# Setup phase: value evacuation split between the Vector and Scalar engines, with value, weight and input-load steps rescheduled

A Trainium2 kernel in raw Bass, reviewed for correctness before it was run.

## The reference

~~~python
import numpy as np
import jax
import jax.numpy as jnp
def _softmax(x, axis=-1):
    return jax.nn.softmax(x, axis=axis)
def _gelu(x):
    return jax.nn.gelu(x, approximate=True)
def _silu(x):
    return jax.nn.silu(x)
def _sigmoid(x):
    return jax.nn.sigmoid(x)
def _layernorm(x, axis=-1, eps=1e-05):
    m = jnp.mean(x, axis=axis, keepdims=True)
    v = jnp.var(x, axis=axis, keepdims=True)
    return (x - m) / jnp.sqrt(v + eps)
def _scatter_add(tgt, idx, src, axis=0):
    return tgt.at[idx].add(src)
def _segment_sum(src, seg, n):
    return jax.ops.segment_sum(src, seg, n)
kernel_name = 'mk_xattn_seq_d1_seqx_r2_ee4a18'
def setup_inputs(seed: int=0):
    np.random.seed(seed)
    _w = jnp.asarray
    def _rec_inputs():
        import jax
        import jax.numpy as jnp
        _rk = jax.random.key(seed)
        x = 7.22e-05 + 1 * jax.random.normal(jax.random.fold_in(_rk, 1), (32, 512, 512), jnp.float32)
        _lenS = 512 - jax.random.randint(jax.random.fold_in(_rk, 7), (32,), 0, max(1, 512 // 4) + 1, jnp.int32)
        _lenS2 = 77 - jax.random.randint(jax.random.fold_in(_rk, 8), (32,), 0, max(1, 77 // 4) + 1, jnp.int32)
        _ctx_1024P = jax.random.normal(jax.random.fold_in(_rk, 11), (32, 16, 512), jnp.float32)
        _ctx_1024c = jax.random.dirichlet(jax.random.fold_in(_rk, 511), 0.3 * jnp.ones((16,), jnp.float32), (32, 77))
        _ctx_1024t = jnp.einsum('bsk,bkd->bsd', _ctx_1024c, _ctx_1024P)
        _ctx_1024t = _ctx_1024t * jax.lax.rsqrt(jnp.mean(jnp.square(_ctx_1024t)) + 1e-12) * 0.953939
        ctx_1024 = 4.13588e-05 + 0.999923 * (_ctx_1024t + 0.3 * jax.random.normal(jax.random.fold_in(_rk, 611), (32, 77, 512), jnp.float32))
        return (x, ctx_1024)
    x, ctx_1024 = _rec_inputs()
    def _L0_xattn_setup():
        import jax, jax.numpy as jnp
        import numpy as np
        EPS = 1e-06
        ROPE_BASE = 10000.0
        def rmsnorm(x, w):
            return x * jax.lax.rsqrt(jnp.mean(x * x, axis=-1, keepdims=True) + EPS) * w
        def rope(t, offset, head_dim):
            T = t.shape[1]
            half = head_dim // 2
            inv_freq = 1.0 / ROPE_BASE ** (jnp.arange(0, half, dtype=jnp.float32) / half)
            pos = jnp.arange(T, dtype=jnp.float32) + offset
            ang = pos[:, None] * inv_freq[None, :]
            cos = jnp.concatenate([jnp.cos(ang), jnp.cos(ang)], axis=-1)[None, :, None, :]
            sin = jnp.concatenate([jnp.sin(ang), jnp.sin(ang)], axis=-1)[None, :, None, :]
            t1, t2 = (t[..., :half], t[..., half:])
            rot = jnp.concatenate([-t2, t1], axis=-1)
            return t * cos + rot * sin
        key = jax.random.key(seed)
        ks = jax.random.split(key, 6)
        B, Td, Te, d = (4, 1024, 1024, 512)
        s = 1.0 / np.sqrt(d)
        return {'x': jax.random.normal(ks[0], (B, Td, d), jnp.float32), 'encoder_out': jax.random.normal(ks[1], (B, Te, d), jnp.float32), 'norm_w': jnp.ones((d,), jnp.float32), 'Wq': jax.random.normal(ks[2], (d, d), jnp.float32) * s, 'Wkv': jax.random.normal(ks[3], (2 * d, d), jnp.float32) * s, 'Wo': jax.random.normal(ks[4], (d, d), jnp.float32) * s, 'decoder_offset': 0}
    _L0_xattn_all = _L0_xattn_setup()
    _L0_xattn_in = {k: v for k, v in _L0_xattn_all.items() if k in ('norm_w', 'Wq', 'Wkv', 'Wo')}
    del _L0_xattn_all
    return {'x': x, 'ctx_1024': ctx_1024, 'L0_xattn_norm_w': _L0_xattn_in['norm_w'], 'L0_xattn_Wq': _L0_xattn_in['Wq'], 'L0_xattn_Wkv': _L0_xattn_in['Wkv'], 'L0_xattn_Wo': _L0_xattn_in['Wo']}
def reference(x, ctx_1024, L0_xattn_norm_w, L0_xattn_Wq, L0_xattn_Wkv, L0_xattn_Wo):
    import jax
    import jax.numpy as jnp
    def _L0_xattn_ref(x, encoder_out, norm_w, Wq, Wkv, Wo, decoder_offset):
        import jax, jax.numpy as jnp
        import numpy as np
        EPS = 1e-06
        ROPE_BASE = 10000.0
        def rmsnorm(x, w):
            return x * jax.lax.rsqrt(jnp.mean(x * x, axis=-1, keepdims=True) + EPS) * w
        def rope(t, offset, head_dim):
            T = t.shape[1]
            half = head_dim // 2
            inv_freq = 1.0 / ROPE_BASE ** (jnp.arange(0, half, dtype=jnp.float32) / half)
            pos = jnp.arange(T, dtype=jnp.float32) + offset
            ang = pos[:, None] * inv_freq[None, :]
            cos = jnp.concatenate([jnp.cos(ang), jnp.cos(ang)], axis=-1)[None, :, None, :]
            sin = jnp.concatenate([jnp.sin(ang), jnp.sin(ang)], axis=-1)[None, :, None, :]
            t1, t2 = (t[..., :half], t[..., half:])
            rot = jnp.concatenate([-t2, t1], axis=-1)
            return t * cos + rot * sin
        B, Td, d = x.shape
        Te = encoder_out.shape[1]
        H = 16
        D = d // H
        residual = x
        h = rmsnorm(x, norm_w)
        q = (h @ Wq.T).reshape(B, Td, H, D)
        kv = (encoder_out @ Wkv.T).reshape(B, Te, 2, H, D)
        k, v = (kv[:, :, 0], kv[:, :, 1])
        q = rope(q, decoder_offset, D)
        k = rope(k, 0, D)
        scale = 1.0 / np.sqrt(D)
        scores = jnp.einsum('bqhd,bkhd->bhqk', q, k) * scale
        attn = jax.nn.softmax(scores, axis=-1)
        out = jnp.einsum('bhqk,bkhd->bqhd', attn, v).reshape(B, Td, d)
        out = out @ Wo.T
        return residual + out
    x = _L0_xattn_ref(x, ctx_1024, L0_xattn_norm_w, L0_xattn_Wq, L0_xattn_Wkv, L0_xattn_Wo, 0)
    return x
_drawn_inputs = setup_inputs
def setup_inputs(seed=0):
    import zlib
    import numpy as np
    out = dict(_drawn_inputs(seed))
    spreads = {'L0_xattn_norm_w': (1.0, 0.2)}
    factors = {}
    for name, (base, spread) in spreads.items():
        noise = np.random.default_rng([zlib.crc32(name.encode()), seed]).standard_normal(out[name].shape)
        drawn = base * np.exp(spread * noise) if base else spread * noise
        out[name] = jnp.asarray(drawn.astype(out[name].dtype))
    for name, factor in factors.items():
        out[name] = (out[name] * factor).astype(out[name].dtype)
    return out
~~~

## The kernel before

This version passed the check below.

Parts that the change does not touch are left out, as marked.

~~~python
from contextlib import ExitStack
import concourse.bass as bass
from concourse import mybir
F32 = mybir.dt.float32
F16 = mybir.dt.float16
ALU = mybir.AluOpType
ACT = mybir.ActivationFunctionType
AX = mybir.AxisListType
ABSMAX = bass.bass_isa.ReduceOp.absmax
P = 128
B, T, D = 32, 512, 512
S = 77
H, HD = 16, 32
KT = D // P
TT = T // P
G = H * HD // P
J = P // HD
UNITS = B * G
NTOK = B * S
CT = (NTOK + P - 1) // P
KCHUNK = (T // S) * S
EPS = 1e-6
TINY = 1e-30
W_TOP = 64.0
H_GAIN = 64.0
Q_TOP = 0.125
Q_GAIN = Q_TOP / (W_TOP * H_GAIN)
K_TOP = 8.0
O_TOP = 256.0
STACK = 3 * HD + 2
FIRST, LAST = -3, B + 2
LOOP_FROM, LOOP_TO = 4, B - 4
LO_V = 1
SWAP = [(d + HD // 2) % HD for d in range(HD)]
C_ID, C_COSQ, C_SINQ = 0, P, P + T
C_COSK, C_SINK = P + 2 * T, P + 2 * T + S
C_END = P + 2 * T + 2 * S
def shape_constants():
# ... lines 39 to 53 left out
    return c
def wait_from_first(eng, sem, value):
    if not isinstance(value, int) or value > 0:
        eng.wait_ge(sem, value)
class Slot:
    def __init__(self, pair, parity, g, steady):
# ... lines 60 to 71 left out
class Input:
    def __init__(self, nc, ctx, x, ident):
        sb = lambda name, shape, dt=F32: ctx.enter_context(nc.sbuf_tensor(name, shape, dt))
        sem = lambda name: ctx.enter_context(nc.semaphore(name))
# ... lines 76 to 94 left out
    def square(self, act, t):
# ... lines 96 to 99 left out
        wait_from_first(act, self.rstd_b, t.s + 6)
        self.nc.scalar.activation(self.junk[:, :], self.x_in[:, par, j, :], ACT.Square, scale=D ** -0.5 / H_GAIN,
                                  accum_out=self.sumsq[:, j:j + 1]).then_inc(self.squared, 1)
    def root(self, pool, t):
# ... lines 104 to 111 left out
    def normalise(self, act, t):
        b, half, par, j = t.unit(-8)
        act.wait_ge(self.rstd_b, t.s + 9)
        if j == 0:
            wait_from_first(act, self.turned, 4 * (b - 2) + 4)
        self.nc.scalar.activation(self.x_norm[:, par, j, :], self.x_in[:, par, j, :], ACT.Copy,
                                  scale=self.rstd[:, j:j + 1]).then_inc(self.normed, 1)
    def turn(self, pe, t, bank):
        b, half, par = t.batch(1)
        for j in range(TT):
            mm = self.nc.tensor.transpose(bank[:, j * P:(j + 1) * P],
                                          self.x_norm[:, par, j, t.g * P:(t.g + 1) * P], self.ident)
        mm.then_inc(self.turned, 1)
    def high(self, act, t, bank):
        b, half, par = t.batch(1)
        act.wait_ge(self.turned, t.s + 5)
        self.nc.scalar.activation(self.h_t[:, par, 0, t.g, :], bank[:, :], ACT.Copy).then_inc(self.h_hi, 1)
    def low(self, dve, t, bank):
        b, half, par = t.batch(1)
        dve.wait_ge(self.h_hi, t.s + 5)
        self.nc.vector.tensor_tensor(self.h_t[:, par, 1, t.g, :], bank[:, :], self.h_t[:, par, 0, t.g, :],
                                     ALU.subtract).then_inc(self.h_lo, 1)
def setup_block(nc, sb_keep, inp, x_ctx, norm_w, w_q, w_kv, w_o, consts_in, k_hi_dram, k_lo_dram, v_dram):
    consts, wq, wo, scales = sb_keep
    ident = consts[:, C_ID:C_ID + P]
    V, K, Q, O = range(4)
    mats = [w_kv[D:2 * D, :], w_kv[0:D, :], w_q, w_o]
    chunks = [(c, min(KCHUNK, NTOK - c)) for c in range(0, NTOK, KCHUNK)]
    k_items = [(q, m) for q in range(len(chunks)) for m in range(G)]
    NK = len(k_items)
    fill = [Slot(i // 2, i % 2, g, False) for i in range(FIRST, 0) for g in range(G)]
    LATE = 8
    CRING, NRING = 5, 3
    BANKS, DIAGS = 3, 4
    def tokens(t):
        return min(P, NTOK - t * P)
    order = [("square", 0), ("norm", 0), ("gain", V), ("turn", "c", 0, 0), ("square", 1), ("norm", 1), ("turn", "c", 1, 0)]
    order += [("turn", "w", V, k) for k in range(KT)] + [("square", 2), ("norm", 2), ("square", 3), ("gain", K)]
    beside = {t: [("turn", "w", K, t)] for t in range(KT)}
    for n in range(2 * KT):
        beside.setdefault(1 + n, []).append(("w_square", *divmod(n, KT)))
    for q, (c, cols) in enumerate(chunks):
        beside.setdefault(min((c + cols + P - 1) // P, CT - 1), []).append(("table", q))
    for t in range(CT):
        if t + 4 < CT:
            order.append(("square", t + 4))
        if t + 3 < CT:
            order.append(("norm", t + 3))
        if t < CT - LATE:
            order.append(("value", t))
        if t + 2 < CT:
            order.append(("turn", "c", t + 2, 0))
        order.append(("spread", t))
        order += beside.get(t, [])
    order.append(("scales",))
    late = {1: [("gain", Q)], 8: [("gain", O), ("undo",)]}
    for m, first in ((Q, 3), (O, 10)):
        for k in range(KT):
            late.setdefault(first + k, []).append(("turn", "w", m, k))
    for n in range(LATE):
        late.setdefault(NK - 1 - 3 * (LATE - 1 - n), []).append(("value", CT - LATE + n))
    for n in range(NK):
        order.append(("key", n))
        order += [("fill", fill[f]) for f in range(n * len(fill) // (NK - G), (n + 1) * len(fill) // (NK - G)) if f < len(fill)]
        order += late.get(n, [])
    turns = [step for step in order if step[0] == "turn"]
    number = {step: z for z, step in enumerate(turns)}
    with ExitStack() as ctx:
        sb = lambda name, shape, dt=F32: ctx.enter_context(nc.sbuf_tensor(name, shape, dt))
        sem = lambda name: ctx.enter_context(nc.semaphore(name))
        ps = lambda name, shape: ctx.enter_context(nc.psum_tensor(name, shape, F32))
        w_nat = sb("w_nat", [P, 2, KT, D])
        kv_t = sb("kv_t", [P, 2, 2, KT, D], F16)
        w_col = sb("w_col", [P, KT])
        q_col = sb("q_col", [P, KT])
        c_nat = sb("c_nat", [P, CRING, D])
        c_norm = sb("c_norm", [P, NRING, D])
        c_t = sb("c_t", [P, 2, KT, NTOK], F16)
        c_mean = sb("c_mean", [P, CT])
        c_floor = sb("c_floor", [P, CT])
        c_scale = sb("c_scale", [P, CT])
        c_size = sb("c_size", [P, CT])
        c_diag = sb("c_diag", [P, DIAGS, P])
        n_row = sb("n_row", [P, NTOK])
        n_sin = sb("n_sin", [P, NTOK])
        v_row = sb("v_row", [P, 2, D])
        swapped = sb("k_swapped", [P, 2, KCHUNK])
        cos_part = sb("k_cos_part", [P, 2, KCHUNK])
# ... lines 200 to 210 left out
        inv = sb("inv", [P, 4])
        gain = sb("gain", [P, 4])
        bound2 = sb("bound2", [P, 2])
        root = sb("root", [P, 2])
# ... lines 215 to 257 left out
        block = ctx.enter_context(nc.Block())
        def size(n):
            return chunks[k_items[n][0]][1]
        def key_sum(eng, do, n):
            eng.wait_ge(k_read, n + 1)
            eng.wait_ge(k_sin, n + 1)
            if n >= 2:
                eng.wait_ge(k_lo, n - 1)
            if n >= 1:
                eng.wait_ge(k_full, n)
            do.tensor_tensor(k_rot[:, n % 2, 0:size(n)], cos_part[:, n % 2, 0:size(n)],
                             sin_part[:, n % 2, 0:size(n)], ALU.add).then_inc(k_full, 1)
        @block.sync
        def _(sp):
            def load_w(m):
                if m >= 2:
                    sp.wait_ge(turned, number["turn", "w", m - 2, KT - 1] + 1)
                    sp.wait_ge(w_squared, 2 * KT)
                    sp.wait_ge(gained, m - 1)
                sp.dma_start(w_nat[:, m % 2, :, :], mats[m].rearrange("(t p) d -> p t d", p=P)).then_inc(w_in[m % 2], 16)
            def load_c(t):
                n = tokens(t)
                if t >= CRING:
                    sp.wait_ge(c_normed, t - CRING + 1)
                sp.dma_start(c_nat[0:n, t % CRING, :], x_ctx[t * P:t * P + n, :]).then_inc(c_in[t % CRING], 16)
            load_c(0)
            sp.dma_start(consts[:, C_ID:C_ID + P], consts_in[:, C_ID:C_ID + P]).then_inc(ident_in, 16)
            load_w(V)
            for t in range(1, 4):
                load_c(t)
            load_w(K)
            sp.dma_start(w_col[:, :], norm_w.rearrange("(k p) -> p k", p=P), allow_slow_non_contiguous=True).then_inc(col_in, 16)
            for t in range(4, CT):
                load_c(t)
                if t == CRING:
                    sp.dma_start(consts[:, P:C_END], consts_in[:, P:C_END]).then_inc(const_in, 16)
            for b, m in enumerate((Q, O)):
                sp.dma_start(inp.x_in[:, b, :, :], inp.x_load[b]).then_inc(inp.x_got[b], 16)
                load_w(m)
            def store_keys(n):
                q, m = k_items[n]
                c, cols = chunks[q]
                rows = slice(m * P, (m + 1) * P)
                sp.wait_ge(k_hi, n + 1)
                sp.dma_start(k_hi_dram[rows, c:c + cols], k_part[:, n % 2, 0, 0:cols]).then_inc(k_out[n % 2], 16)
                sp.wait_ge(k_lo, n + 1)
                sp.dma_start(k_lo_dram[rows, c:c + cols], k_part[:, n % 2, 1, 0:cols]).then_inc(k_out[n % 2], 16)
            for step in order:
                if step[0] == "key" and step[1] >= 2:
                    store_keys(step[1] - 2)
                elif step[0] == "fill" and step[1].i == -1 and step[1].g == 0:
                    sp.wait_ge(inp.normed, TT)
                    sp.dma_start(inp.x_in[:, 0, :, :], inp.x_load[2]).then_inc(inp.x_got[0], 16)
            store_keys(NK - 2)
            store_keys(NK - 1)
            for n in range(2):
                sp.wait_ge(k_out[n], 32 * ((NK + 1 - n) // 2))
                sp.wait_ge(v_out[n], 16 * ((CT + 1 - n) // 2))
        @block.tensor
        def _(pe):
            pe.wait_ge(ident_in, 16)
            pe.wait_ge(set_ready, 6)
            for step in order:
                if step[0] == "turn":
                    z = number[step]
                    if z >= BANKS:
                        pe.wait_ge(lo_done, z - BANKS + 1)
                    _, what, m, k = step
                    if what == "w":
                        pe.wait_ge(w_in[m % 2], 16 * (m // 2 + 1))
                        for t in range(KT):
                            mm = nc.tensor.transpose(tp[:, z % BANKS, t * P:(t + 1) * P],
                                                     w_nat[:, m % 2, t, k * P:(k + 1) * P], ident)
                    else:
                        t, n = m, tokens(m)
                        pe.wait_ge(c_normed, t + 1)
                        for k in range(KT):
                            mm = nc.tensor.transpose(tp[:, z % BANKS, k * P:k * P + n],
                                                     c_norm[0:n, t % NRING, k * P:(k + 1) * P], ident[0:n, 0:n])
                    mm.then_inc(turned, 1)
                elif step[0] == "spread":
                    t, n = step[1], tokens(step[1])
                    pe.wait_ge(c_diagonal, t + 1)
                    wait_from_first(pe, n_copied, t)
                    nc.tensor.matmul(hp[:, 0:n], ones[0:n, :], c_diag[0:n, t % DIAGS, 0:n],
                                     start=True, stop=True).then_inc(n_spread, 1)
                elif step[0] == "value":
                    t, rows = step[1], tokens(step[1])
                    last = max(number["turn", "c", t, 0], number["turn", "w", V, KT - 1])
                    pe.wait_ge(lo_done, last + 1)
                    if t >= 2:
                        pe.wait_ge(v_copied, t - 1)
                    for k in range(KT):
                        for h, w in ((0, 0), (0, 1), (1, 0)):
                            mm = nc.tensor.matmul(vp[0:rows, t % 2, :], c_t[:, h, k, t * P:t * P + rows],
                                                  kv_t[:, V, w, k, :], start=(k == 0 and h == 0 and w == 0),
                                                  stop=(k == KT - 1 and h == 1))
                    mm.then_inc(v_done, 1)
                elif step[0] == "key":
                    n = step[1]
                    q, m = k_items[n]
                    c, cols = chunks[q]
                    if n == 0:
                        pe.wait_ge(lo_done, number["turn", "c", CT - 1, 0] + 1)
                    if n >= 2:
                        pe.wait_ge(k_read, n - 1)
                    for k in range(KT):
                        for w, h in ((0, 0), (0, 1), (1, 0)):
                            mm = nc.tensor.matmul(kp[:, n % 2, 0:cols], kv_t[:, K, w, k, m * P:(m + 1) * P],
                                                  c_t[:, h, k, c:c + cols], start=(k == 0 and h == 0 and w == 0),
                                                  stop=(k == KT - 1 and w == 1))
                    mm.then_inc(k_done, 1)
                elif step[0] == "fill" and step[1].batch_ok(1):
                    t = step[1]
                    if t.g == 0:
                        pe.wait_ge(inp.normed, TT)
                        pe.wait_ge(n_copied, CT)
                    wait_from_first(pe, inp.h_lo, t.s + 4)
                    inp.turn(pe, t, hp)
        def item(step):
            z = number[step]
            _, what, m, k = step
            src = tp[:, z % BANKS, :]
            if what == "c":
                n = tokens(m)
                src = src.rearrange("p (k n) -> p k n", k=KT)[:, :, 0:n]
                return src, [c_t[:, part, :, m * P:m * P + n] for part in range(2)], None
            dst = [(kv_t[:, m, part, k, :] if m in (V, K) else (wq, wo)[m - Q][:, part, k, :]) for part in range(2)]
            return src, dst, (q_col[:, k:k + 1] if m == Q else gain[:, m:m + 1])
        @block.scalar
        def _(act):
            taken = []
            def square(sem, rows, src, dst, scale):
                if taken:
                    act.wait_ge(taken[-1], taken.count(taken[-1]))
                nc.scalar.activation(s_junk[0:rows, :], src, ACT.Square, scale=scale, accum_out=dst).then_inc(sem, 1)
                taken.append(sem)
            def key_high(n):
                act.wait_ge(scaled, 1)
                act.wait_ge(k_full, n + 1)
                if n >= 2:
                    act.wait_ge(k_out[n % 2], 32 * (n // 2))
                nc.scalar.activation(k_part[:, n % 2, 0, 0:size(n)], k_rot[:, n % 2, 0:size(n)], ACT.Copy,
                                     scale=k_gain[:, :]).then_inc(k_hi, 1)
            act.wait_ge(set_ready, 6)
            for step in order:
                if step[0] == "square":
                    t, n = step[1], tokens(step[1])
                    act.wait_ge(c_in[t % CRING], 16 * (t // CRING + 1))
                    square(c_squared, n, c_nat[0:n, t % CRING, :], c_mean[0:n, t:t + 1], D ** -0.5 / H_GAIN)
                elif step[0] == "turn":
                    src, dst, scale = item(step)
                    act.wait_ge(turned, number[step] + 1)
                    if step[1] == "w":
                        act.wait_ge(gained, step[2] + 1)
                    nc.scalar.activation(dst[0], src, ACT.Copy, scale=1.0 if scale is None else scale).then_inc(hi_done, 1)
                elif step[0] == "w_square":
                    _, m, t = step
                    act.wait_ge(w_in[m % 2], 16)
                    square(w_squared, P, w_nat[:, m, t, :], w_square[:, m * KT + t:m * KT + t + 1], D ** -0.5)
                elif step[0] == "spread":
                    t, n = step[1], tokens(step[1])
                    act.wait_ge(n_spread, t + 1)
                    nc.scalar.activation(n_row[:, t * P:t * P + n], hp[:, 0:n], ACT.Copy).then_inc(n_copied, 1)
                elif step[0] == "value":
                    t, rows = step[1], tokens(step[1])
                    act.wait_ge(v_done, t + 1)
                    act.wait_ge(c_sized, t + 1)
                    if t >= 2:
                        act.wait_ge(v_out[t % 2], 16 * (t // 2))
                    nc.scalar.activation(v_row[0:rows, t % 2, :], vp[0:rows, t % 2, :], ACT.Copy,
                                         scale=c_size[0:rows, t:t + 1]).then_inc(v_copied, 1)
                    act.wait_ge(v_copied, t + 1)
                    act.dma_start(v_dram[t * P:t * P + rows, :], v_row[0:rows, t % 2, :]).then_inc(v_out[t % 2], 16)
                elif step[0] == "key" and step[1] >= 1:
                    key_high(step[1] - 1)
                elif step[0] == "fill":
                    t = step[1]
                    if t.has(-9):
                        inp.square(act, t)
                    if t.batch_ok(1):
                        inp.high(act, t, hp)
                    if t.has(-8):
                        inp.normalise(act, t)
            key_high(NK - 1)
        @block.gpsimd
        def _(pool):
            nc.gpsimd.memset(tiny[:, :], TINY).then_inc(set_ready, 1)
            nc.gpsimd.memset(inp.minus_half[:, :], -0.5).then_inc(set_ready, 1)
            nc.gpsimd.memset(inp.scaled_eps[:, :], EPS / (H_GAIN * H_GAIN)).then_inc(set_ready, 1)
            nc.gpsimd.memset(halves[:, :], 0.5).then_inc(set_ready, 1)
            nc.gpsimd.memset(c_floor[:, CT - 1:CT], 0.0).then_inc(set_ready, 1)
            pool.wait_ge(set_ready, 6)
            reduced = 0
            for step in order:
                if step[0] == "square":
                    t, n = step[1], tokens(step[1])
                    pool.wait_ge(c_squared, t + 1)
                    nc.gpsimd.tensor_tensor(c_floor[0:n, t:t + 1], c_mean[0:n, t:t + 1], tiny[0:n, :],
                                            ALU.add).then_inc(c_floored, 1)
                    pool.wait_ge(c_floored, t + 1)
                    nc.gpsimd.tensor_tensor(c_scale[0:n, t:t + 1], c_floor[0:n, t:t + 1], inp.minus_half[0:n, :],
                                            ALU.pow).then_inc(c_rooted, 1)
                elif step[0] == "gain":
                    m = step[1]
                    pool.wait_ge(top_in, m + 1 + (m >= Q))
                    if m == Q:
                        nc.gpsimd.partition_all_reduce(top_all[:, 4:5], tops[:, 4:5], P, ABSMAX).then_inc(top_out, 1)
                    nc.gpsimd.partition_all_reduce(top_all[:, m:m + 1], tops[:, m:m + 1], P, ABSMAX).then_inc(top_out, 1)
                elif step[0] == "scales":
                    pool.wait_ge(row_top_in, 3)
                    nc.gpsimd.partition_all_reduce(top_all[:, 5:8], tops[:, 5:8], P, ABSMAX).then_inc(row_top_out, 1)
                    pool.wait_ge(bounded2, 1)
                    nc.gpsimd.tensor_tensor(root[:, :], bound2[:, :], halves[:, :], ALU.pow).then_inc(rooted, 1)
                elif step[0] == "key":
                    n = step[1]
                    q, m = k_items[n]
# ... lines 475 to 479 left out
                    nc.gpsimd.tensor_tensor(sin_part[:, n % 2, 0:size(n)], swapped[:, n % 2, 0:size(n)],
                                            n_sin[:, c:c + cols], ALU.mult).then_inc(k_sin, 1)
                    if n % 3 < 2:
                        key_sum(pool, nc.gpsimd, n)
# ... lines 484 to 486 left out
        def _(dve):
# ... lines 488 to 492 left out
            def key_low(n):
                dve.wait_ge(k_hi, n + 1)
                nc.vector.scalar_tensor_tensor(out=k_part[:, n % 2, 1, 0:size(n)], in0=k_rot[:, n % 2, 0:size(n)],
                                               scalar=k_gain[:, :], in1=k_part[:, n % 2, 0, 0:size(n)],
                                               op0=ALU.mult, op1=ALU.subtract).then_inc(k_lo, 1)
            nc.vector.memset(ones[:, :], 1.0).then_inc(set_ready, 1)
            dve.wait_ge(ident_in, 16)
            for step in order:
                if step[0] == "turn":
                    src, dst, scale = item(step)
                    dve.wait_ge(hi_done, number[step] + 1)
                    if scale is None:
                        nc.vector.tensor_tensor(dst[1], src, dst[0], ALU.subtract).then_inc(lo_done, 1)
                    else:
                        nc.vector.scalar_tensor_tensor(out=dst[1], in0=src, scalar=scale, in1=dst[0],
                                                       op0=ALU.mult, op1=ALU.subtract).then_inc(lo_done, 1)
                elif step[0] == "gain":
                    m = step[1]
                    if m == Q:
# ... lines 512 to 518 left out
                    link(nc.vector.tensor_scalar(w_top[:, m:m + 1], top_all[:, m:m + 1],
                                                 top_all[:, 4:5] if m == Q else 1.0, TINY, ALU.mult, ALU.max))
                    link(nc.vector.reciprocal(inv[:, m:m + 1], w_top[:, m:m + 1]))
                    last = nc.vector.tensor_scalar(gain[:, m:m + 1], inv[:, m:m + 1], W_TOP, None, ALU.mult)
                    if m == Q:
                        link(last)
                        last = nc.vector.tensor_scalar(q_col[:, :], w_col[:, :], gain[:, m:m + 1], None, ALU.mult)
                    last.then_inc(gained, 1)
                elif step[0] == "norm":
                    t, n = step[1], tokens(step[1])
                    dve.wait_ge(c_rooted, t + 1)
                    if t >= NRING:
                        dve.wait_ge(turned, number["turn", "c", t - NRING, 0] + 1)
                    nc.vector.tensor_scalar(c_norm[0:n, t % NRING, :], c_nat[0:n, t % CRING, :], c_scale[0:n, t:t + 1], None,
                                            ALU.mult).then_inc(c_normed, 1)
                    nc.vector.reciprocal(c_size[0:n, t:t + 1], c_scale[0:n, t:t + 1]).then_inc(c_sized, 1)
                    dve.wait_ge(c_sized, t + 1)
                    if t >= DIAGS:
                        dve.wait_ge(n_spread, t - DIAGS + 1)
                    nc.vector.tensor_scalar(c_diag[0:n, t % DIAGS, :], ident[0:n, :], c_size[0:n, t:t + 1], None,
                                            ALU.mult).then_inc(c_diagonal, 1)
                elif step[0] == "table":
                    q = step[1]
                    c, cols = chunks[q]
                    dve.wait_ge(const_in, 16)
                    dve.wait_ge(n_copied, (c + cols + P - 1) // P)
                    n_chunk, sin_chunk = (a[:, c:c + cols].rearrange("p (b s) -> p b s", s=S) for a in (n_row, n_sin))
                    cos_k, sin_k = (consts[:, col:col + S].unsqueeze(1).to_broadcast([P, cols // S, S])
                                    for col in (C_COSK, C_SINK))
                    nc.vector.tensor_tensor(sin_chunk, n_chunk, sin_k, ALU.mult).then_inc(sined, 1)
                    dve.wait_ge(sined, q + 1)
                    nc.vector.tensor_tensor(n_chunk, n_chunk, cos_k, ALU.mult).then_inc(tabled, 1)
                elif step[0] == "scales":
                    dve.wait_ge(w_squared, 2 * KT)
                    for m in (V, K):
                        nc.vector.tensor_reduce(tops[:, 5 + m:6 + m], w_square[:, m * KT:(m + 1) * KT],
                                                AX.X, ALU.max).then_inc(row_top_in, 1)
                    dve.wait_ge(c_floored, CT)
                    nc.vector.tensor_reduce(tops[:, 7:8], c_floor[:, :], AX.X, ALU.max).then_inc(row_top_in, 1)
                    dve.wait_ge(row_top_out, 1)
                    nc.vector.tensor_scalar(bound2[:, :], top_all[:, 5:7], top_all[:, 7:8], TINY,
                                            ALU.mult, ALU.max).then_inc(bounded2, 1)
                    dve.wait_ge(rooted, 1)
                    link(nc.vector.scalar_tensor_tensor(out=bound[:, :], in0=root[:, :], scalar=D * H_GAIN, in1=gain[:, 0:2],
                                                        op0=ALU.mult, op1=ALU.mult))
                    link(nc.vector.reciprocal(bound_inv[:, :], bound[:, :]))
                    nc.vector.tensor_scalar(scales[:, 1:2], bound_inv[:, V:V + 1], O_TOP, None, ALU.mult)
                    nc.vector.tensor_scalar(k_gain[:, :], bound_inv[:, K:K + 1], K_TOP, None, ALU.mult).then_inc(scaled, 1)
                elif step[0] == "undo":
                    nc.vector.tensor_scalar(product[:, 0:1], w_top[:, Q:Q + 1], w_top[:, K:K + 1],
                                            HD ** -0.5 / (Q_TOP * K_TOP * W_TOP), ALU.mult, ALU.mult)
                    link(nc.vector.tensor_scalar(product[:, 1:2], w_top[:, O:O + 1], w_top[:, V:V + 1],
                                                 1.0 / (W_TOP * W_TOP * O_TOP), ALU.mult, ALU.mult))
                    nc.vector.tensor_tensor(scales[:, 0:1], product[:, 0:1], bound[:, K:K + 1], ALU.mult)
                    nc.vector.tensor_tensor(scales[:, 2:3], product[:, 1:2], bound[:, V:V + 1], ALU.mult)
                elif step[0] == "key":
                    n = step[1]
                    q, m = k_items[n]
# ... lines 577 to 579 left out
                    if n >= 2:
                        dve.wait_ge(k_sin, n - 1)
                        dve.wait_ge(k_full, n - 1)
                    nc.vector.tensor_tensor(cos_part[:, n % 2, 0:size(n)], kp[:, n % 2, 0:size(n)],
                                            n_row[:, c:c + cols], ALU.mult)
                    nc.vector.stream_shuffle(swapped[:, n % 2, 0:size(n)], kp[:, n % 2, 0:size(n)], SWAP).then_inc(k_read, 1)
                    if n >= 1:
                        if n % 3 == 0:
# ... lines 588 to 594 left out
def attention_block(nc, sb_keep, inp, x, out, k_hi_dram, k_lo_dram, v_dram):
# ... lines 596 to 606 left out
    READY = 3
    with ExitStack() as ctx:
        sb = lambda name, shape, dt=F32: ctx.enter_context(nc.sbuf_tensor(name, shape, dt))
        ps = lambda name, shape: ctx.enter_context(nc.psum_tensor(name, shape, F32))
        sem = lambda name: ctx.enter_context(nc.semaphore(name))
# ... lines 612 to 636 left out
        SPARE = 4
        PROJECT = 10
# ... lines 639 to 667 left out
        block = ctx.enter_context(nc.Block())
        def run(eng, body):
            for i in range(LOOP_FROM):
                for g in range(G):
# ... lines 672 to 680 left out
        def _(sp):
# ... lines 682 to 690 left out
            def slot(t):
# ... lines 692 to 715 left out
                if g == 0 and t.batch_ok(0):
# ... lines 717 to 722 left out
                    for part, src in enumerate((k_hi_heads, k_hi_heads, k_lo_heads)):
                        sp.dma_start(k_stack[part * HD:(part + 1) * HD, par, :, :], src[b]).then_inc(k_got[par], 16)
                if g == 2 and t.batch_ok(1):
                    b, half, par = t.batch(1)
# ... lines 727 to 729 left out
                if g % 2 == 0 and t.has(2):
# ... lines 731 to 734 left out
                    for j in range(J):
                        rows = slice(j * HD, (j + 1) * HD)
                        for part, src in enumerate((0, 1, 0)):
                            sp.dma_start(q_stack[part * HD:(part + 1) * HD, h:h + 2, j, :],
                                         q_part[rows, h:h + 2, src, :]).then_inc(stacked[h // 2], 16)
            run(sp, slot)
            for j in range(TT):
                sp.wait_ge(stored[j], 16 * B)
        @block.tensor
        def _(pe):
            def slot(t):
                i, s, g = t.i, t.s, t.g
                if t.has(4):
# ... lines 748 to 750 left out
                    if h == 0:
                        pe.wait_ge(k_got[par], 16 * 3 * (half + 1))
                    pe.wait_ge(max_red, s - 1 if t.steady else min(s - 1, UNITS))
                    if not t.steady:
                        wait_from_first(pe, exped, s - 4)
# ... lines 756 to 859 left out
        def _(act):
            def slot(t):
                i, s, g = t.i, t.s, t.g
                if t.has(2):
                    act.wait_ge(max_t, s - 1)
                    wait_from_first(act, max_stacked[g], 32 * i)
                    nc.scalar.activation(max_row[:, g % 2, :], max_bank(t, 1)[0:2 * J, 0:T], ACT.Copy).then_inc(max_rows, 1)
                if t.has(1):
                    b, half, par, h = t.unit(1)
                    act.wait_ge(q_full, s)
                    wait_from_first(act, stacked[h // 2], 16 * 3 * J * b)
                    nc.scalar.activation(q_part[:, h, 0, :], q_rot[:, :], ACT.Copy).then_inc(q_hi, 1)
                if t.has(4):
                    act.wait_ge(scored, s - 3)
                    wait_from_first(act, p_lo_v, s - 5)
                    wait_from_first(act, p_lo_p, s - 5)
                    nc.scalar.activation(probs[:, g % 2, :, :], score_ps[0:S, :, :], ACT.Exp,
                                         scale=exp_scale[0:S, :]).then_inc(exped, 1)
                if t.has(-9):
                    inp.square(act, t)
                if t.has(6):
                    b, half, par, h = t.unit(6)
                    act.wait_ge(o_turned, s - 5)
                    wait_from_first(act, projected, 4 * (b - 2) + 4)
                    nc.scalar.activation(o_part[:, par, 0, h, :], b_ps[:, :], ACT.Copy).then_inc(o_hi, 1)
                if t.has(4):
                    act.wait_ge(exped, s - 3)
                    wait_from_first(act, valued, s - 5)
                    nc.scalar.activation(p_part[:, g % 2, 0, :, :], probs[:, g % 2, :, :], ACT.Copy).then_inc(p_hi, 1)
                if g == 2 and t.batch_ok(0):
                    b, half, par = t.batch(0)
                    act.wait_ge(v_got[par], 16 * (half + 1))
                    wait_from_first(act, valued, 4 * (b - 2) + 4)
                    nc.scalar.activation(v_part[:, par, :, 0:HD], v_sb[:, par, :].rearrange("s (h d) -> s h d", d=HD),
                                         ACT.Copy, scale=v_gain[0:S, :]).then_inc(v_hi, 1)
                if t.batch_ok(1):
                    inp.high(act, t, turn_bank(t))
# ... lines 897 to 900 left out
        def _(pool):
# ... lines 902 to 904 left out
            def slot(t):
# ... lines 906 to 913 left out
                if t.has(0):
                    pool.wait_ge(q_read, s + 1)
                    wait_from_first(pool, q_full, s)
                    nc.gpsimd.tensor_tensor(sin_part[:, :], swapped[:, :], sin_q, ALU.mult).then_inc(q_sin, 1)
                if t.has(4):
                    pool.wait_ge(p_hi, s - 3)
# ... lines 920 to 923 left out
        def _(dve):
            nc.vector.memset(k_diag[:, :, :, :], 0.0).then_inc(zeroed, 1)
            nc.vector.tensor_copy(ident16[:, :], ident).then_inc(ready, 1)
            def slot(t):
# ... lines 928 to 933 left out
                def output():
                    if t.has(11):
# ... lines 936 to 938 left out
                        nc.vector.scalar_tensor_tensor(out=res[:, j, :], in0=projection_bank(t, 1)[:, :], scalar=out_scale, in1=res[:, j, :],
                                                       op0=ALU.mult, op1=ALU.add).then_inc(added, 1)
                def divide():
                    if t.has(6):
# ... lines 943 to 948 left out
                        nc.vector.tensor_tensor(
                            o_norm[:, :, :].rearrange("p (b q) (j c) -> p b (q j) c", b=2, c=HD), o_heads[:, :, :, 0:HD],
                            recip[:, :].rearrange("p (b n) -> p b n", b=2).unsqueeze(3).to_broadcast([P, 2, TT * J // 2, HD]),
                            ALU.mult).then_inc(o_full, 1)
                for stage in (output, divide) if t.steady or s <= UNITS + 1 else (divide, output):
                    stage()
# ... lines 955 to 981 left out
                if g == 2 and t.batch_ok(0):
                    b, half, par = t.batch(0)
                    dve.wait_ge(v_hi, b + 1)
                    nc.vector.scalar_tensor_tensor(
                        out=v_part[:, par, :, HD + 1:2 * HD + 1], in0=v_sb[:, par, :].rearrange("s (h d) -> s h d", d=HD),
                        scalar=v_gain[0:S, :], in1=v_part[:, par, :, 0:HD], op0=ALU.mult, op1=ALU.subtract).then_inc(v_lo, 1)
                if t.batch_ok(1):
                    inp.low(dve, t, turn_bank(t))
            run(dve, slot)
def cross_attention(nc, x, ctx_in, norm_w, w_q, w_kv, w_o, consts_in, out):
    with ExitStack() as ctx:
        sb = lambda name, shape, dt: ctx.enter_context(nc.sbuf_tensor(name, shape, dt))
        k_hi_dram = nc.dram_tensor("k_hi_dram", [D, NTOK], F16, kind="Internal").ap()
        k_lo_dram = nc.dram_tensor("k_lo_dram", [D, NTOK], F16, kind="Internal").ap()
        v_dram = nc.dram_tensor("v_dram", [NTOK, D], F32, kind="Internal").ap()
# ... lines 997 to 1006 left out
def kernel(x, ctx_1024, L0_xattn_norm_w, L0_xattn_Wq, L0_xattn_Wkv, L0_xattn_Wo):
# ... lines 1008 to 1017 left out
    aps = [nc.dram_tensor(name, a.shape, mybir.dt.from_np(a.dtype), kind="ExternalInput").ap()
           for name, a in arrays.items()]
    out = nc.dram_tensor("out", (B, T, D), F32, kind="ExternalOutput").ap()
# ... lines 1021 to 1023 left out
~~~

## The change

The change balances the setup phase by moving the scaled copy of the early value tiles out of PSUM from ScalarE to VectorE, while ScalarE keeps the nine late tiles and issues every store. Early value tiles are spread evenly over the context-tile loop, and late ones evenly over the key loop. The Q and O weight loads and the second x load move into the key loop, so that the O load and the second x load no longer compete with the context loads, and the Q and O gain and transpose steps move later to match.

~~~diff
--- before.py
+++ after.py
@@ -139,9 +139,9 @@
     chunks = [(c, min(KCHUNK, NTOK - c)) for c in range(0, NTOK, KCHUNK)]
     k_items = [(q, m) for q in range(len(chunks)) for m in range(G)]
     NK = len(k_items)
     fill = [Slot(i // 2, i % 2, g, False) for i in range(FIRST, 0) for g in range(G)]
-    LATE = 8
+    LATE = 9
     CRING, NRING = 5, 3
     BANKS, DIAGS = 3, 4
     def tokens(t):
         return min(P, NTOK - t * P)
@@ -156,21 +156,20 @@
         if t + 4 < CT:
             order.append(("square", t + 4))
         if t + 3 < CT:
             order.append(("norm", t + 3))
-        if t < CT - LATE:
-            order.append(("value", t))
+        order += [("value", n) for n in range(CT - LATE) if (n + 1) * CT // (CT - LATE) - 1 == t]
         if t + 2 < CT:
             order.append(("turn", "c", t + 2, 0))
         order.append(("spread", t))
         order += beside.get(t, [])
     order.append(("scales",))
-    late = {1: [("gain", Q)], 8: [("gain", O), ("undo",)]}
-    for m, first in ((Q, 3), (O, 10)):
+    late = {4: [("gain", Q)], 10: [("gain", O), ("undo",)]}
+    for m, first in ((Q, 6), (O, 12)):
         for k in range(KT):
             late.setdefault(first + k, []).append(("turn", "w", m, k))
     for n in range(LATE):
-        late.setdefault(NK - 1 - 3 * (LATE - 1 - n), []).append(("value", CT - LATE + n))
+        late.setdefault((n + 1) * NK // LATE - 1, []).append(("value", CT - LATE + n))
     for n in range(NK):
         order.append(("key", n))
         order += [("fill", fill[f]) for f in range(n * len(fill) // (NK - G), (n + 1) * len(fill) // (NK - G)) if f < len(fill)]
         order += late.get(n, [])
@@ -290,11 +289,11 @@
             for t in range(4, CT):
                 load_c(t)
                 if t == CRING:
                     sp.dma_start(consts[:, P:C_END], consts_in[:, P:C_END]).then_inc(const_in, 16)
-            for b, m in enumerate((Q, O)):
+            def load_x(b):
                 sp.dma_start(inp.x_in[:, b, :, :], inp.x_load[b]).then_inc(inp.x_got[b], 16)
-                load_w(m)
+            load_x(0)
             def store_keys(n):
                 q, m = k_items[n]
                 c, cols = chunks[q]
                 rows = slice(m * P, (m + 1) * P)
@@ -302,10 +301,17 @@
                 sp.dma_start(k_hi_dram[rows, c:c + cols], k_part[:, n % 2, 0, 0:cols]).then_inc(k_out[n % 2], 16)
                 sp.wait_ge(k_lo, n + 1)
                 sp.dma_start(k_lo_dram[rows, c:c + cols], k_part[:, n % 2, 1, 0:cols]).then_inc(k_out[n % 2], 16)
             for step in order:
-                if step[0] == "key" and step[1] >= 2:
-                    store_keys(step[1] - 2)
+                if step[0] == "key":
+                    if step[1] >= 2:
+                        store_keys(step[1] - 2)
+                    if step[1] == 0:
+                        load_w(Q)
+                    elif step[1] == 3:
+                        load_x(1)
+                    elif step[1] == 5:
+                        load_w(O)
                 elif step[0] == "fill" and step[1].i == -1 and step[1].g == 0:
                     sp.wait_ge(inp.normed, TT)
                     sp.dma_start(inp.x_in[:, 0, :, :], inp.x_load[2]).then_inc(inp.x_got[0], 16)
             store_keys(NK - 2)
@@ -383,8 +389,21 @@
                 src = src.rearrange("p (k n) -> p k n", k=KT)[:, :, 0:n]
                 return src, [c_t[:, part, :, m * P:m * P + n] for part in range(2)], None
             dst = [(kv_t[:, m, part, k, :] if m in (V, K) else (wq, wo)[m - Q][:, part, k, :]) for part in range(2)]
             return src, dst, (q_col[:, k:k + 1] if m == Q else gain[:, m:m + 1])
+        def value_out(eng, t):
+            rows = tokens(t)
+            eng.wait_ge(v_done, t + 1)
+            eng.wait_ge(c_sized, t + 1)
+            if t >= 1:
+                eng.wait_ge(v_copied, t)
+            if t >= 2:
+                eng.wait_ge(v_out[t % 2], 16 * (t // 2))
+            dst, src, size = v_row[0:rows, t % 2, :], vp[0:rows, t % 2, :], c_size[0:rows, t:t + 1]
+            if t < CT - LATE:
+                nc.vector.tensor_scalar(dst, src, size, None, ALU.mult).then_inc(v_copied, 1)
+            else:
+                nc.scalar.activation(dst, src, ACT.Copy, scale=size).then_inc(v_copied, 1)
         @block.scalar
         def _(act):
             taken = []
             def square(sem, rows, src, dst, scale):
@@ -398,8 +417,11 @@
                 if n >= 2:
                     act.wait_ge(k_out[n % 2], 32 * (n // 2))
                 nc.scalar.activation(k_part[:, n % 2, 0, 0:size(n)], k_rot[:, n % 2, 0:size(n)], ACT.Copy,
                                      scale=k_gain[:, :]).then_inc(k_hi, 1)
+            def store_value(t):
+                act.wait_ge(v_copied, t + 1)
+                act.dma_start(v_dram[t * P:t * P + tokens(t), :], v_row[0:tokens(t), t % 2, :]).then_inc(v_out[t % 2], 16)
             act.wait_ge(set_ready, 6)
             for step in order:
                 if step[0] == "square":
                     t, n = step[1], tokens(step[1])
@@ -419,17 +441,16 @@
                     t, n = step[1], tokens(step[1])
                     act.wait_ge(n_spread, t + 1)
                     nc.scalar.activation(n_row[:, t * P:t * P + n], hp[:, 0:n], ACT.Copy).then_inc(n_copied, 1)
                 elif step[0] == "value":
-                    t, rows = step[1], tokens(step[1])
-                    act.wait_ge(v_done, t + 1)
-                    act.wait_ge(c_sized, t + 1)
-                    if t >= 2:
-                        act.wait_ge(v_out[t % 2], 16 * (t // 2))
-                    nc.scalar.activation(v_row[0:rows, t % 2, :], vp[0:rows, t % 2, :], ACT.Copy,
-                                         scale=c_size[0:rows, t:t + 1]).then_inc(v_copied, 1)
-                    act.wait_ge(v_copied, t + 1)
-                    act.dma_start(v_dram[t * P:t * P + rows, :], v_row[0:rows, t % 2, :]).then_inc(v_out[t % 2], 16)
+                    t = step[1]
+                    if t >= CT - LATE:
+                        value_out(act, t)
+                        store_value(t)
+                    elif t >= 1:
+                        store_value(t - 1)
+                    if t == CT - LATE - 1:
+                        store_value(t)
                 elif step[0] == "key" and step[1] >= 1:
                     key_high(step[1] - 1)
                 elif step[0] == "fill":
                     t = step[1]
@@ -536,8 +557,10 @@
                     if t >= DIAGS:
                         dve.wait_ge(n_spread, t - DIAGS + 1)
                     nc.vector.tensor_scalar(c_diag[0:n, t % DIAGS, :], ident[0:n, :], c_size[0:n, t:t + 1], None,
                                             ALU.mult).then_inc(c_diagonal, 1)
+                elif step[0] == "value" and step[1] < CT - LATE:
+                    value_out(dve, step[1])
                 elif step[0] == "table":
                     q = step[1]
                     c, cols = chunks[q]
                     dve.wait_ge(const_in, 16)
~~~

## The check

The check is the build for the chip, then a run in the instruction-level simulator with its race detector on. The run must end, and the outputs must be finite and agree with the reference within bounds. The ways it can end:

A. it passes
B. a data race: two accesses to the same memory (SBUF, PSUM or DRAM) that nothing orders, a PSUM bank conflict among them
C. a semaphore race: a wait that different increments can meet, or an increment or clear that is not ordered with a wait and can change what the wait sees
D. deadlock or hang: instructions wait on each other for ever, whether the build finds the cycle, the simulator stops, or the run times out
E. NaN or inf turns up in an output or on the way
F. wrong values: finite, but they differ from the reference by more than the check allows
G. a read of memory that was never written or still holds another tile's data, or an access out of bounds
H. the build refuses the kernel: no space, an operand or instruction that the hardware rules do not allow, or a check of the builder such as low-precision accumulation
I. the chip stops the program with an error

## The review, before the run

Sizes: CT = 20 (last tile 32 rows), NK = 24, LATE = 9, so CT - LATE = 11.

**Schedule.** Early values 0..10 land at t = 0, 2, 4, 6, 8, 9, 11, 13, 15, 17, 19. Each appears once, in increasing order, with t >= n. `("turn", "c", n, 0)` and `("norm", n)` therefore precede value n. Late values 11..19 land after keys 1, 4, 7, 9, 12, 15, 17, 20, 23. All 20 are present and monotone, so `v_done` counting holds.

**`v_copied`, now incremented by two engines.** This is the place that deserves the least trust. VectorE makes increments 1..11 and ScalarE 12..20. `value_out` has `if t >= 1: eng.wait_ge(v_copied, t)`, so ScalarE's tile 11 waits for all eleven VectorE increments before adding its own. Every threshold therefore names one exact copy. `k_full` already uses the same chain.

**`vp` banks.** PE writes `vp[:, t % 2]` after `v_copied >= t - 1`, meaning tile t-2 has been read. The reader waits `v_done >= t + 1`. At the handover, PE tile 12 needs 11 (VectorE's tile 10) and tile 13 needs 12 (ScalarE's tile 11). No bank is shared in flight.

**`v_row` and `v_out`.** A writer waits `v_out[t % 2] >= 16 * (t // 2)`. Tile 11 needs 80, which is stores 1, 3, 5, 7, 9. Tile 12 needs 96, which is stores 0, 2, ..., 10. `store_value` waits `v_copied >= t + 1` before its DMA. Stores on one semaphore cannot overlap, because store t follows a copy that waited for store t-2.

**Store count.** ScalarE issues store t-1 at value step t for t = 1..10, and store 10 at step 10 through `if t == CT - LATE - 1`. Tiles 11..19 are stored at their own steps. That gives 20, ten per parity, matching SP's final wait of 160 on each.

**Lagged-store deadlock.** VectorE at value t needs store t-2, which ScalarE issues at step value t-1. That store needs only `v_copied >= t - 1`, from VectorE's value t-2. At step 10, store 10 waits for VectorE's copy at that same step, and this copy needs store 8, issued at step 9. Each dependency points to an earlier step, or to another engine in the same step without a return edge.

**VectorE prerequisites.** `c_sized` is its own increment from the earlier norm. PE's value waits on `lo_done` from earlier turns. Nothing waits on a later VectorE step.

**Weight loads.** `load_w(Q)` at key 0 keeps its waits on V's last turn, `w_squared >= 8` and `gained >= 1`. Gain Q comes after key 4 and turns Q after keys 6..9. `load_w(O)` at key 5 follows `store_keys(3)`, which needs `k_lo >= 4`; that needs gain Q at most, and Q was requested at key 0. Gain O comes after key 10 and turns O after keys 12..15. The dictionary entries do not overwrite each other.

**Input loads.** `load_x(0)` still precedes the key loop. `load_x(1)` at key 3 is first consumed by fill 7, the unit-4 square, after key 13. The reload of half 0 occurs at fill 8, after key 14, and waits `normed >= TT`. The normalisations are fills 4..7, so four increments exist by then.

**Operands and numerics.** The new VectorE `tensor_scalar` has one PSUM tensor, a `[P, 1]` SBUF scalar and an fp32 SBUF output, all starting at partition 0. The Trainium skill's PSUM page allows VectorE to read PSUM this way. The arithmetic is still a per-row fp32 multiply. No new buffer is allocated.

**Left open.** The hidden gain and key bodies are unchanged. The reordering keeps gain before turn and load before gain on every engine.

Chances: A 91%, B 2%, C 2%, D 3%, E 0.3%, F 0.7%, G 0.5%, H 0.4%, I 0.1%.

Forecast: A

## The result

The version passed the check.

## Which parts matter

Each of these was run through the same check:

- the change without its part at lines 143 to 143 (from `LATE = 8`) of the kernel before: passed the check
- the change without its part at lines 423 to 540 (from `t, rows = step[1], tokens(step[1])`) of the kernel before: passed the check

## Why

The version passed. Each engine's key steps, turns, gains and values come from the same `order` list. The shared order tends to point waits at an earlier step or at another engine in the same step, so whatever lags or moves has to be checked. The riskiest places follow.

**`v_copied` with two incrementing engines.** CT is 20 and LATE is 9, so VectorE copies tiles 0 to 10 and ScalarE copies tiles 11 to 19. PE overwrites `vp[:, t % 2]` after `pe.wait_ge(v_copied, t - 1)`, so the count must name exact tiles.

At the handover two lines give that order. ScalarE runs `store_value(10)` first, which waits `v_copied >= 11`. Then `value_out(act, 11)` waits `eng.wait_ge(v_copied, t)`, also 11. A third wait stands behind them. ScalarE's key 1 step comes before its value 11 and runs `key_high(0)`, which waits `act.wait_ge(scaled, 1)`. VectorE raises `scaled` in its scales step, after copy 10 in its own order. Losing both lines would therefore not by itself let copy 11 run ahead of copy 10 in this schedule (not run).

**The lagged stores.** VectorE's copy t waits `v_out[t % 2] >= 16 * (t // 2)`, which needs store t-2. In the early part, ScalarE issues that store at value step t-1, and it needs only copy t-2. The chain runs backwards only.

The last early store needs its own line, `if t == CT - LATE - 1: store_value(t)`. Without it, store 10 is never issued. Tile 12 needs 96 on `v_out[0]`, and stores 0, 2, 4, 6 and 8 give 80, so ScalarE would wait for ever (not run).

**`v_row`.** A slot is rewritten only after `v_out` confirms store t-2. Two stores on one semaphore are therefore never in flight together, and a count cannot be met by the wrong DMA.

**Moved weight loads.** SP issues `load_w(O)` at key 5, after `store_keys(3)`. PE first needs it for turn O after key 12. A load placed at key 15 would hang. There SP first runs `store_keys(13)`, which needs PE's key 13. In PE's order, the O turn waiting on `w_in[1]` stands before key 13, and SP has not yet issued the load that would satisfy it (not run).

**Moved x load.** `load_x(1)` at key 3 precedes the fills that square its half, which begin after key 13 if `has(-9)` means unit s + 9. The Slot body is left out.

**Numerics.** The copy is the same fp32 multiplication by `c_size` on either engine, and the output agreed within bounds.

**What the partial runs decide.** With `LATE = 8` the handover moves to tile 12 and the check still passes, so 9 is not the only value that passes. Without the part at lines 423 to 540, which by its range returns the copies to ScalarE, the new schedule also passes. The moved steps thus hold apart from the engine split.

No run keeps the old schedule with the split, isolates the moved loads or removes a guard. The hidden gain, key and Slot lines are covered only by the passing runs.

## On a chip

The pass does not show real DMA arrival times, so whether the later weight and x loads still hide behind the key loop is open; nothing shown times it. The Trainium skill's PSUM page says two engines on one bank and quadrant at once raise an error on the chip; the `v_done` and `v_copied` waits keep PE and the copying engine apart there, as the code shows.

## The review in hindsight

The forecast was right. The deciding step was counting `v_copied`, `v_out` and the stores by tile number across the handover from tile 10 to tile 11, and then following the lagged store backwards to show that it has no return edge.

One point was thinner than it looks. The review credits `if t >= 1: eng.wait_ge(v_copied, t)` alone for the handover order. ScalarE has already waited for the same count in `store_value(10)`, and for `scaled` in `key_high(0)`, so the place named as deserving the least trust is guarded more than once.

The flush of store 10 was counted, but not named as the line whose loss would hang tile 12. The closing remark on hidden gain and key bodies is fair, since those lines are left out.

## What to carry to other kernels

When a step moves to another engine while its semaphore stays, number the increments across the handover and check that every threshold names one exact set of increments, so that different increments cannot meet it. When stores lag their copies by one step, look for the line that flushes the last one, and count it against the next wait on that buffer. When a load moves into a loop, list what the issuing queue waits for before the issue, and check that none of it comes after a consumer of that load in any engine's order.
